# Input staging of the fused grouped convolution and mixing kernel: a phase split of x on the scalar engine with its own double buffer, planar phase layout for the rounded tiles, and a deeper load lead

A Trainium2 kernel in raw Bass, reviewed for correctness before it was run.

## The reference

~~~python
import numpy as np
import jax
import jax.numpy as jnp
def _softmax(x, axis=-1):
    return jax.nn.softmax(x, axis=axis)
def _gelu(x):
    return jax.nn.gelu(x, approximate=True)
def _silu(x):
    return jax.nn.silu(x)
def _sigmoid(x):
    return jax.nn.sigmoid(x)
def _layernorm(x, axis=-1, eps=1e-05):
    m = jnp.mean(x, axis=axis, keepdims=True)
    v = jnp.var(x, axis=axis, keepdims=True)
    return (x - m) / jnp.sqrt(v + eps)
def _scatter_add(tgt, idx, src, axis=0):
    return tgt.at[idx].add(src)
def _segment_sum(src, seg, n):
    return jax.ops.segment_sum(src, seg, n)
kernel_name = 'mk_cond_resid_d2_seqx_r2_8d22db'
def setup_inputs(seed: int=0):
    np.random.seed(seed)
    _w = jnp.asarray
    def _rec_inputs():
        import jax
        import jax.numpy as jnp
        _rk = jax.random.key(seed)
        x = -0.000125 + 0.9999 * jax.random.normal(jax.random.fold_in(_rk, 1), (64, 128, 2048), jnp.float32)
        _lenS = 128 - jax.random.randint(jax.random.fold_in(_rk, 7), (64,), 0, max(1, 128 // 4) + 1, jnp.int32)
        _lenS2 = 128 - jax.random.randint(jax.random.fold_in(_rk, 8), (64,), 0, max(1, 128 // 4) + 1, jnp.int32)
        cond_128 = 0.0061147 + 1.02565 * jax.random.normal(jax.random.fold_in(_rk, 11), (64, 128), jnp.float32)
        fside_S_0 = -0.022604 + 0.987366 * jax.random.normal(jax.random.fold_in(_rk, 12), (128,), jnp.float32)
        return (x, cond_128, fside_S_0)
    x, cond_128, fside_S_0 = _rec_inputs()
    def _L0_cond_setup():
        import jax, jax.numpy as jnp
        import numpy as np
        from jax import lax
        N, C_IN, L = (32, 128, 2048)
        C_OUT, K, GROUPS = (128, 9, 4)
        C_DIM, PAD, STRIDE = (128, 4, 1)
        key = jax.random.key(seed)
        k1, k2, k3, k4, k5 = jax.random.split(key, 5)
        x = jax.random.normal(k1, (N, C_IN, L), dtype=jnp.float32)
        c = jax.random.normal(k2, (N, C_DIM), dtype=jnp.float32)
        weight = jax.random.normal(k3, (C_OUT, C_IN // GROUPS, K), dtype=jnp.float32)
        c_weight = jax.random.normal(k4, (C_OUT, C_DIM), dtype=jnp.float32)
        bias = jax.random.normal(k5, (C_OUT,), dtype=jnp.float32)
        return {'x': x, 'c': c, 'weight': weight, 'c_weight': c_weight, 'bias': bias}
    _L0_cond_all = _L0_cond_setup()
    _L0_cond_in = {k: v for k, v in _L0_cond_all.items() if k in ('weight', 'c_weight')}
    del _L0_cond_all
    def _L1_cond_setup():
        import jax, jax.numpy as jnp
        import numpy as np
        K = 8
        T = 1.0
        D_EMBD = 128
        IN_C = 128
        OUT_C = 128
        BS = 32
        H = 2048
        HID = 128
        key = jax.random.key(seed)
        ks = jax.random.split(key, 10)
        s = lambda fan_in: 1.0 / np.sqrt(fan_in)
        return {'x': jax.random.normal(ks[0], (BS, IN_C, H), dtype=jnp.float32), 'embedding': jax.random.normal(ks[1], (BS, D_EMBD), dtype=jnp.float32), 'W0': jax.random.normal(ks[2], (D_EMBD, HID), dtype=jnp.float32) * s(D_EMBD), 'b0': jnp.zeros((HID,), dtype=jnp.float32), 'W1': jax.random.normal(ks[3], (HID, HID), dtype=jnp.float32) * s(HID), 'b1': jnp.zeros((HID,), dtype=jnp.float32), 'W2': jax.random.normal(ks[4], (HID, K), dtype=jnp.float32) * s(HID), 'b2': jnp.zeros((K,), dtype=jnp.float32), 'weight': jax.random.normal(ks[5], (K, OUT_C, IN_C, 1), dtype=jnp.float32) * s(IN_C), 'bias_k': jax.random.normal(ks[6], (K, OUT_C), dtype=jnp.float32) * 0.1}
    _L1_cond_all = _L1_cond_setup()
    _L1_cond_in = {k: v for k, v in _L1_cond_all.items() if k in ('W0', 'b0', 'W1', 'b1', 'W2', 'b2', 'weight', 'bias_k')}
    del _L1_cond_all
    return {'x': x, 'cond_128': cond_128, 'fside_S_0': fside_S_0, 'L0_cond_weight': _L0_cond_in['weight'], 'L0_cond_c_weight': _L0_cond_in['c_weight'], 'L1_cond_W0': _L1_cond_in['W0'], 'L1_cond_b0': _L1_cond_in['b0'], 'L1_cond_W1': _L1_cond_in['W1'], 'L1_cond_b1': _L1_cond_in['b1'], 'L1_cond_W2': _L1_cond_in['W2'], 'L1_cond_b2': _L1_cond_in['b2'], 'L1_cond_weight': _L1_cond_in['weight'], 'L1_cond_bias_k': _L1_cond_in['bias_k']}
def reference(x, cond_128, fside_S_0, L0_cond_weight, L0_cond_c_weight, L1_cond_W0, L1_cond_b0, L1_cond_W1, L1_cond_b1, L1_cond_W2, L1_cond_b2, L1_cond_weight, L1_cond_bias_k):
    import jax
    import jax.numpy as jnp
    def _L0_cond_ref(x, c, weight, c_weight, bias):
        import jax, jax.numpy as jnp
        import numpy as np
        from jax import lax
        N, C_IN, L = (32, 128, 2048)
        C_OUT, K, GROUPS = (128, 9, 4)
        C_DIM, PAD, STRIDE = (128, 4, 1)
        out = lax.conv_general_dilated(x, weight, window_strides=(STRIDE,), padding=[(PAD, PAD)], dimension_numbers=('NCH', 'OIH', 'NCH'), feature_group_count=GROUPS)
        ctx = jnp.einsum('nd,od->no', c, c_weight)
        out = out + ctx[:, :, None] + bias[None, :, None]
        return out
    def _L1_cond_ref(x, embedding, W0, b0, W1, b1, W2, b2, weight, bias_k):
        import jax, jax.numpy as jnp
        import numpy as np
        K = 8
        T = 1.0
        D_EMBD = 128
        IN_C = 128
        OUT_C = 128
        BS = 32
        H = 2048
        HID = 128
        h = jax.nn.gelu(embedding @ W0 + b0, approximate=False)
        h = jax.nn.gelu(h @ W1 + b1, approximate=False)
        att = jax.nn.softmax((h @ W2 + b2) / T, axis=-1)
        agg_w = jnp.einsum('bk,koi->boi', att, weight[..., 0])
        agg_b = att @ bias_k
        out = jnp.einsum('boi,bih->boh', agg_w, x) + agg_b[:, :, None]
        return out
    x = x + _L0_cond_ref(x, cond_128, L0_cond_weight, L0_cond_c_weight, fside_S_0)
    x = x + _L1_cond_ref(x, cond_128, L1_cond_W0, L1_cond_b0, L1_cond_W1, L1_cond_b1, L1_cond_W2, L1_cond_b2, L1_cond_weight, L1_cond_bias_k)
    return x
_drawn_inputs = setup_inputs
def setup_inputs(seed=0):
    import zlib
    import numpy as np
    out = dict(_drawn_inputs(seed))
    spreads = {'L1_cond_b0': (0.0, 0.627), 'L1_cond_b1': (0.0, 0.436), 'L1_cond_b2': (0.0, 0.348)}
    factors = {'L1_cond_bias_k': 33.446}
    for name, (base, spread) in spreads.items():
        noise = np.random.default_rng([zlib.crc32(name.encode()), seed]).standard_normal(out[name].shape)
        drawn = base * np.exp(spread * noise) if base else spread * noise
        out[name] = jnp.asarray(drawn.astype(out[name].dtype))
    for name, factor in factors.items():
        out[name] = (out[name] * factor).astype(out[name].dtype)
    return out
~~~

## The kernel before

This version passed the check below.

~~~python
from contextlib import ExitStack
import concourse.bass as bass
from concourse import mybir
F32 = mybir.dt.float32
F32R = mybir.dt.float32r
ALU = mybir.AluOpType
ACT = mybir.ActivationFunctionType
AX = mybir.AxisListType
P = 128
PH = 4
U = 4
Q = 32
DMA = 16
AHEAD = 3
LAG = 4
def after(sample, lag):
    n, k = sample
    return n + (k + lag) // U, (k + lag) % U
def number(sample):
    n, k = sample
    return n * U + k
def done(sample, each=1, lag=0):
    n, k = sample
    return n * (U * each) + (k + 1 + lag) * each
def buf(sample):
    return sample[1] % 2
def uses(sample):
    n, k = sample
    return n * (U // 2) + k // 2
def at_least(eng, sem, value):
    if isinstance(value, int) and value <= 0:
        return
    eng.wait_ge(sem, value)
def cond_resid_kernel(nc, x, cond, bias, conv_w, ctx_w, w0, b0, w1, b1, w2, b2, mix_w, mix_b, out):
    NS, C, T = x.shape
    CG, K = conv_w.shape[1:]
    G = C // CG
    NK = mix_b.shape[0]
    N = T // PH
    M = K + PH - 1
    ROUNDS = NS // U
    PC = NK + 1
    CONV, MIX = 3 * M, 3 * G
    STEPS = CONV + MIX
    assert C == P and CG == Q and G == PH and N == 512 and K == 2 * PH + 1 and NS % U == 0
    assert NK * NS == 512 and LAG * (G - 1) < MIX + 1
    with ExitStack() as stack:
        def sb(name, shape, dt=F32):
            return stack.enter_context(nc.sbuf_tensor(name, shape, dt))
        def sem(name):
            return stack.enter_context(nc.semaphore(name))
        def two(make, name, *args):
            return [make(f"{name}{k}", *args) for k in range(2)]
        x_in = two(sb, "x_in", [P, T])
        x_hi = two(sb, "x_hi", [P, 2, N + 2, 2], F32R)
        x_lo = two(sb, "x_lo", [P, 2, N + 2, 2], F32R)
        def x_inner(tile):
            return tile[:, :, 1:N + 1, :]
        def x_halo(tile):
            return tile[:, :, 0:N + 2:N + 1, :]
        def x_at(tile, rows, m):
            return tile[rows, m % PH // 2, m // PH:m // PH + N, m % 2]
        y_hi = two(sb, "y_hi", [P, G, N], F32R)
        y_lo = two(sb, "y_lo", [P, G, N], F32R)
        z_out = two(sb, "z_out", [P, T])
        par = [sb(f"par{k}", [P, PC]) for k in range(U)]
        mix_prod = sb("mix_prod", [P, NK, P])
        mix_sum_f = sb("mix_sum_f", [P, P])
        mix_f = sb("mix_f", [P, P])
        mix_parts = two(sb, "mix_parts", [P, 2, P], F32R)
        mix_rep = two(sb, "mix_rep", [P, G, 2, P], F32R)
        mix_dram = [nc.dram_tensor(f"mix_dram{k}", [P, 2, P], F32, kind="Internal").ap() for k in range(2)]
        cw_hi = sb("cw_hi", [P, M, P], F32R)
        cw_lo = sb("cw_lo", [P, M, P], F32R)
        cw_nat = sb("cw_nat", [P, CG, K])
        cw_rep = sb("cw_rep", [P, K, G, CG])
        wt_f = sb("wt_f", [P, K, Q])
        wt_hi = sb("wt_hi", [P, K, Q], F32R)
        wt_lo = sb("wt_lo", [P, K, Q], F32R)
        ctxw_nat = sb("ctxw_nat", [P, P])
        cond_nat = sb("cond_nat", [NS, P])
        cond_t = sb("cond_t", [P, NS])
        ctxw_t = sb("ctxw_t", [P, P])
        w0_sb = sb("w0_sb", [P, P])
        w1_sb = sb("w1_sb", [P, P])
        w2_sb = sb("w2_sb", [P, NK])
        b2_sb = sb("b2_sb", [1, NK])
        cols = sb("cols", [P, 3])
        mixb_sb = sb("mixb_sb", [NK, P])
        mixw_nat = sb("mixw_nat", [P, NK, P])
        mixw_t = sb("mixw_t", [P, NK, P])
        h1 = sb("h1", [P, NS])
        h2 = sb("h2", [P, NS])
        ident = sb("ident", [P, P])
        ones = sb("ones", [NS, P])
        logit = sb("logit", [NS, NK])
        top = sb("top", [NS, 1])
        ntop = sb("ntop", [NS, 1])
        expd = sb("expd", [NS, NK])
        total = sb("total", [NS, 1])
        inv = sb("inv", [NS, 1])
        att = sb("att", [NS, NK])
        mixb_t = sb("mixb_t", [P, NK])
        aggb_prod = sb("aggb_prod", [P, NS, NK])
        att_diag = sb("att_diag", [NS, NS, NK])
        ctx_c = sb("ctx_c", [P, NS])
        agg_b = sb("agg_b", [P, NS])
        table = sb("table", [P, NS, PC])
        ps = stack.enter_context(nc.psum_tensor("ps", [P, 8, 512], F32))
        y_ps = ps[:, 0:G, :]
        z_ps = ps[:, G:G + PH, :]
        wt_ps = ps[:, 0:3, :].rearrange("p b (k o) -> p (b k) o", k=4)
        weights_loaded = sem("weights_loaded")
        conv_w_loaded = sem("conv_w_loaded")
        ident_made = sem("ident_made")
        consts_made = sem("consts_made")
        cw_cleared = sem("cw_cleared")
        halos_cleared = sem("halos_cleared")
        taps_spread = sem("taps_spread")
        taps_turned = sem("taps_turned")
        wt_copied = sem("wt_copied")
        wt_split = sem("wt_split")
        cw_hi_placed = sem("cw_hi_placed")
        cw_lo_placed = sem("cw_lo_placed")
        cond_turned = sem("cond_turned")
        cond_copied = sem("cond_copied")
        mixw_turned = sem("mixw_turned")
        mixw_copied = sem("mixw_copied")
        mlp_mm = sem("mlp_mm")
        mlp_act = sem("mlp_act")
        soft = sem("soft")
        ctx_mm = sem("ctx_mm")
        ctx_made = sem("ctx_made")
        ctx_mix_mm = sem("ctx_mix_mm")
        att_mm = sem("att_mm")
        table_made = sem("table_made")
        x_loaded = two(sem, "x_loaded")
        x_hi_made = sem("x_hi_made")
        x_lo_made = sem("x_lo_made")
        y_ready = sem("y_ready")
        y_hi_made = sem("y_hi_made")
        y_lo_made = sem("y_lo_made")
        par_made = sem("par_made")
        prod_made = sem("prod_made")
        mix_sum = sem("mix_sum")
        mix_hi_made = sem("mix_hi_made")
        mix_made = sem("mix_made")
        mix_stored = two(sem, "mix_stored")
        mix_loaded = two(sem, "mix_loaded")
        z_ready = sem("z_ready")
        z_read = sem("z_read")
        z_stored = two(sem, "z_stored")
        def exists(sample):
            n, _ = sample
            return not isinstance(n, int) or 0 <= n < ROUNDS
        def is_sample(s, b):
            return isinstance(s[0], int) and number(s) == b
        def pipeline(eng, slot):
            last = ROUNDS - 1
            for k in range(U):
                slot((0, k))
            with eng.Fori(1, last) as n:
                for k in range(U):
                    slot((n, k))
            for s in range(U * last, NS + 2):
                slot((s // U, s % U))
        block = stack.enter_context(nc.Block())
        @block.sync
        def _(sp):
            def ahead(*values):
                for v in values:
                    if not isinstance(v, int):
                        sp.compute_val(v)
                return values
            def load(s):
                if not exists(s):
                    return
                b, taken = ahead(number(s), done(s, lag=-2))
                at_least(sp, x_lo_made, taken)
                sp.dma_start(x_in[buf(s)][:, :], x[b, :, :]).then_inc(x_loaded[buf(s)], DMA)
            def store_mix(s):
                if not exists(s):
                    return
                b = buf(s)
                made, taken = ahead(done(s), DMA * G * uses(s))
                sp.wait_ge(mix_made, made)
                at_least(sp, mix_loaded[b], taken)
                sp.dma_start(mix_dram[b][:, :, :], mix_parts[b][:, :, :].bitcast(F32)).then_inc(mix_stored[b], DMA)
            def load_mix(s):
                if not exists(s):
                    return
                b = buf(s)
                stored, mixed = ahead(DMA * (uses(s) + 1), done(s, PH, lag=-2))
                sp.wait_ge(mix_stored[b], stored)
                at_least(sp, z_ready, mixed)
                for r in range(PH):
                    sp.dma_start(mix_rep[b][Q * r:Q * r + Q, :, :, :].bitcast(F32).rearrange("c g h o -> c g (h o)"),
                                 mix_dram[b].rearrange("(g c) h o -> c g (h o)", g=G)).then_inc(mix_loaded[b], DMA)
            def store(s):
                if not exists(s):
                    return
                b, read = ahead(number(s), done(s, 2))
                sp.wait_ge(z_read, read)
                sp.dma_start(out[b, :, :], z_out[buf(s)][:, :]).then_inc(z_stored[buf(s)], DMA)
            sp.dma_start(cw_nat[:, :, :], conv_w[:, :, :]).then_inc(conv_w_loaded, DMA)
            load((0, 0))
            for to, of in (
                (cond_nat[:, :], cond[:, :]),
                (ctxw_nat[:, :], ctx_w[:, :]),
                (w0_sb[:, :], w0[:, :]),
                (cols[:, 0:1], bias.rearrange("(c a) -> c a", a=1)),
                (cols[:, 1:2], b0.rearrange("(c a) -> c a", a=1)),
                (cols[:, 2:3], b1.rearrange("(c a) -> c a", a=1)),
                (mixb_sb[:, :], mix_b[:, :]),
                (w1_sb[:, :], w1[:, :]),
                (w2_sb[:, :], w2[:, :]),
                (b2_sb[:, :], b2.rearrange("(a k) -> a k", a=1)),
                (mixw_nat[:, :, :], mix_w.rearrange("k o i a -> o k (i a)")),
            ):
                sp.dma_start(to, of).then_inc(weights_loaded, DMA)
            load((0, 1))
            load((0, 2))
            def slot(s):
                load(after(s, AHEAD))
                store_mix(s)
                store(after(s, -2))
                load_mix(s)
            pipeline(sp, slot)
            sp.wait_ge(z_stored[0], DMA * (NS // 2))
            sp.wait_ge(z_stored[1], DMA * (NS // 2))
        @block.tensor
        def _(pe):
            pe.wait_ge(ident_made, 2)
            pe.wait_ge(taps_spread, 1)
            for k in range(K):
                mm = pe.matmul(ps[:, k // 4, k % 4 * P:k % 4 * P + P],
                               cw_rep[:, k, :, :].rearrange("o q c -> o (q c)"), ident[:, :],
                               start=True, stop=k != K // 2)
                if k == K // 2:
                    mm = pe.matmul(ps[:, k // 4, k % 4 * P:k % 4 * P + P], ident[:, :], ident[:, :],
                                   start=False, stop=True)
            mm.then_inc(taps_turned, 1)
            def turn_cond():
                pe.wait_ge(weights_loaded, DMA * 11)
                pe.transpose(ps[:, 4, 0:NS], cond_nat[:, :], ident[0:NS, 0:NS])
                pe.transpose(ps[:, 4, 3 * P:3 * P + NK], mixb_sb[:, :], ident[0:NK, 0:NK])
                pe.transpose(ps[:, 4, P:2 * P], ctxw_nat[:, :], ident[:, :]).then_inc(cond_turned, 1)
            def first_layer():
                pe.wait_ge(cond_copied, 3)
                pe.matmul(ps[:, 5, 0:NS], w0_sb[:, :], cond_t[:, :], start=True, stop=True).then_inc(mlp_mm, 1)
                pe.matmul(ps[:, 4, 0:NS], ctxw_t[:, :], cond_t[:, :], start=True, stop=True).then_inc(ctx_mm, 1)
            def turn_mixw():
                for k in range(NK):
                    mm = pe.transpose(ps[:, 6 + k // 4, k % 4 * P:k % 4 * P + P], mixw_nat[:, k, :], ident[:, :])
                mm.then_inc(mixw_turned, 1)
            def second_layer():
                pe.wait_ge(mlp_act, 1)
                pe.matmul(ps[:, 5, 0:NS], w1_sb[:, :], h1[:, :], start=True, stop=True).then_inc(mlp_mm, 1)
            def third_layer():
                pe.wait_ge(mlp_act, 2)
                pe.wait_ge(consts_made, 1)
                pe.matmul(ps[0:NS, 5, 0:NK], h2[:, :], w2_sb[:, :], start=True, stop=False)
                pe.matmul(ps[0:NS, 5, 0:NK], ones[0:1, 0:NS], b2_sb[:, :], start=False, stop=True).then_inc(mlp_mm, 1)
            def context_mixed():
                pe.wait_ge(mixw_copied, 1)
                pe.wait_ge(ctx_made, 1)
                for k in range(NK):
                    mm = pe.matmul(ps[:, 6, k * NS:(k + 1) * NS], mixw_t[:, k, :], ctx_c[:, :], start=True, stop=True)
                mm.then_inc(ctx_mix_mm, 1)
            def attention():
                pe.wait_ge(soft, 7)
                pe.matmul(ps[:, 7, :], ones[:, :], att_diag[:, :, :].rearrange("p s k -> p (s k)"),
                          start=True, stop=True).then_inc(att_mm, 1)
            between = {4: (turn_cond,), 10: (first_layer, turn_mixw), 20: (second_layer,), 28: (third_layer,),
                       32: (context_mixed,), 44: (attention,)}
            def conv_step(s, g, i):
                if not exists(s):
                    return
                rows = slice(Q * g, Q * g + Q)
                if i == 0:
                    if g == 0:
                        pe.wait_ge(x_lo_made, done(s))
                    at_least(pe, y_lo_made, done(s, G, lag=-2) + g + 1)
                m, term = i // 3, i % 3
                w, xx = ((cw_hi, x_hi), (cw_lo, x_hi), (cw_hi, x_lo))[term]
                mm = pe.matmul(y_ps[:, g, :], w[rows, m, :], x_at(xx[buf(s)], rows, m),
                               start=i == 0, stop=i == CONV - 1)
                if i == CONV - 1:
                    mm.then_inc(y_ready, 1)
            def mix_step(s, r, i):
                if not exists(s):
                    return
                rows = slice(Q * r, Q * r + Q)
                if i == 0:
                    if r == 0:
                        pe.wait_ge(y_lo_made, done(s, G))
                        pe.wait_ge(mix_loaded[buf(s)], DMA * G * (uses(s) + 1))
                    at_least(pe, z_read, done(s, 2, lag=-2) + r // 2 + 1)
                g, term = i // 3, i % 3
                h, yy = ((0, y_hi), (1, y_hi), (0, y_lo))[term]
                mm = pe.matmul(z_ps[:, r, :], mix_rep[buf(s)][rows, g, h, :], yy[buf(s)][rows, g, :],
                               start=i == 0, stop=i == MIX - 1)
                if i == MIX - 1:
                    mm.then_inc(z_ready, 1)
            def step(s, t, i):
                if i < CONV:
                    conv_step(s, t, i)
                else:
                    mix_step(after(s, -1), t, i - CONV)
            def slot(s):
                for i in range(STEPS):
                    if is_sample(s, 0) and i in between:
                        for part in between[i]:
                            part()
                    for t in range(PH):
                        if i >= LAG * t:
                            step(s, t, i - LAG * t)
                        else:
                            step(after(s, -1), t, i - LAG * t + STEPS)
            pe.wait_ge(cw_hi_placed, PH)
            pe.wait_ge(cw_lo_placed, PH)
            pe.wait_ge(halos_cleared, 4)
            pipeline(pe, slot)
        def copy_taps(eng, groups, write):
            eng.wait_ge(taps_turned, 1)
            for g in groups:
                rows = slice(Q * g, Q * g + Q)
                write(wt_f[rows, :, :], wt_ps[rows, 0:K, Q * g:Q * g + Q]).then_inc(wt_copied, 1)
        @block.scalar
        def _(act):
            def round_y(s, g):
                if not exists(s):
                    return
                act.wait_ge(y_ready, done(s, G, lag=-1) + g + 1)
                if g == 0:
                    at_least(act, z_ready, done(s, PH, lag=-2))
                nc.scalar.activation(y_hi[buf(s)][:, g, :], y_ps[:, g, :], ACT.Copy).then_inc(y_hi_made, 1)
            def take_z(s, h):
                if not exists(s):
                    return
                act.wait_ge(z_ready, done(s, PH, lag=-1) + 2 * h + 2)
                if h == 0:
                    act.wait_ge(par_made, done(s))
                    at_least(act, z_stored[buf(s)], DMA * uses(s))
                pair = slice(2 * h, 2 * h + 2)
                nc.scalar.activation(z_out[buf(s)][:, :].rearrange("c (n q) -> c q n", q=PH)[:, pair, :], z_ps[:, pair, :],
                                     ACT.Identity, bias=par[s[1]][:, NK:NK + 1]).then_inc(z_read, 1)
            def copy(o, i):
                return nc.scalar.activation(o, i, ACT.Copy)
            copy_taps(act, (2, 3), copy)
            act.wait_ge(wt_split, 1)
            act.wait_ge(cw_cleared, 1)
            for r in range(PH):
                copy(cw_hi[:, r:r + K, Q * r:Q * r + Q], wt_hi[:, :, :].bitcast(F32)).then_inc(cw_hi_placed, 1)
            act.wait_ge(weights_loaded, DMA * 11)
            act.wait_ge(mlp_mm, 1)
            nc.scalar.activation(h1[:, :], ps[:, 5, 0:NS], ACT.Gelu, bias=cols[:, 1:2]).then_inc(mlp_act, 1)
            act.wait_ge(mlp_mm, 2)
            nc.scalar.activation(h2[:, :], ps[:, 5, 0:NS], ACT.Gelu, bias=cols[:, 2:3]).then_inc(mlp_act, 1)
            act.wait_ge(soft, 3)
            nc.scalar.activation(expd[:, :], logit[:, :], ACT.Exp, bias=ntop[:, 0:1]).then_inc(mlp_act, 1)
            def slot(s):
                take_z(after(s, -2), 0)
                take_z(after(s, -2), 1)
                for g in range(G):
                    round_y(s, g)
            pipeline(act, slot)
        @block.vector
        def _(dve):
            def round_x(s):
                if not exists(s):
                    return
                dve.wait_ge(x_loaded[buf(s)], DMA * (uses(s) + 1))
                at_least(dve, y_ready, done(s, G, lag=-2))
                nc.vector.tensor_copy(x_inner(x_hi[buf(s)]), x_in[buf(s)][:, :].rearrange("p (n h e) -> p h n e", h=2, e=2)).then_inc(x_hi_made, 1)
            def rest_x(s):
                if not exists(s):
                    return
                dve.wait_ge(x_hi_made, done(s))
                nc.vector.tensor_tensor(x_inner(x_lo[buf(s)]), x_in[buf(s)][:, :].rearrange("p (n h e) -> p h n e", h=2, e=2),
                                        x_inner(x_hi[buf(s)]).bitcast(F32), ALU.subtract).then_inc(x_lo_made, 1)
            def rest_y(s, g):
                if not exists(s):
                    return
                dve.wait_ge(y_hi_made, done(s, G, lag=-1) + g + 1)
                if g == 0:
                    at_least(dve, z_ready, done(s, PH, lag=-2))
                nc.vector.tensor_tensor(y_lo[buf(s)][:, g, :], y_ps[:, g, :], y_hi[buf(s)][:, g, :].bitcast(F32),
                                        ALU.subtract).then_inc(y_lo_made, 1)
            dve.wait_ge(conv_w_loaded, DMA)
            nc.vector.tensor_copy(cw_rep[:, :, :, :],
                                  cw_nat[:, :, :].rearrange("o c k -> o k c").unsqueeze(2)
                                  .broadcast_to([P, K, G, CG])).then_inc(taps_spread, 1)
            copy_taps(dve, (0, 1), nc.vector.tensor_copy)
            dve.wait_ge(wt_copied, PH)
            nc.vector.tensor_copy(wt_hi[:, :, :], wt_f[:, :, :]).then_inc(wt_split, 1)
            dve.wait_ge(wt_split, 1)
            nc.vector.tensor_tensor(wt_lo[:, :, :], wt_f[:, :, :], wt_hi[:, :, :].bitcast(F32),
                                    ALU.subtract).then_inc(wt_split, 1)
            dve.wait_ge(wt_split, 2)
            dve.wait_ge(cw_cleared, 2)
            for r in range(PH):
                nc.vector.tensor_copy(cw_lo[:, r:r + K, Q * r:Q * r + Q], wt_lo[:, :, :].bitcast(F32)
                                      ).then_inc(cw_lo_placed, 1)
            round_x((0, 0))
            rest_x((0, 0))
            dve.wait_ge(cond_turned, 1)
            nc.vector.tensor_copy(cond_t[:, :], ps[:, 4, 0:NS]).then_inc(cond_copied, 1)
            nc.vector.tensor_copy(ctxw_t[:, :], ps[:, 4, P:2 * P]).then_inc(cond_copied, 1)
            nc.vector.tensor_copy(mixb_t[:, :], ps[:, 4, 3 * P:3 * P + NK]).then_inc(cond_copied, 1)
            round_x((0, 1))
            dve.wait_ge(ctx_mm, 1)
            nc.vector.tensor_scalar(ctx_c[:, :], ps[:, 4, 0:NS], cols[:, 0:1], None, ALU.add).then_inc(ctx_made, 1)
            dve.wait_ge(mixw_turned, 1)
            nc.vector.tensor_copy(mixw_t[:, :, :].rearrange("i k o -> i (k o)"),
                                  ps[:, 6:8, :].rearrange("i b n -> i (b n)")).then_inc(mixw_copied, 1)
            dve.wait_ge(mlp_mm, 3)
            nc.vector.tensor_copy(logit[:, :], ps[0:NS, 5, 0:NK]).then_inc(soft, 1)
            dve.wait_ge(soft, 1)
            nc.vector.tensor_reduce(top[:, :], logit[:, :], AX.X, ALU.max).then_inc(soft, 1)
            dve.wait_ge(soft, 2)
            nc.vector.tensor_scalar(ntop[:, :], top[:, :], -1.0, None, ALU.mult).then_inc(soft, 1)
            dve.wait_ge(mlp_act, 3)
            nc.vector.tensor_reduce(total[:, :], expd[:, :], AX.X, ALU.add).then_inc(soft, 1)
            dve.wait_ge(soft, 4)
            nc.vector.reciprocal(inv[:, :], total[:, :]).then_inc(soft, 1)
            dve.wait_ge(soft, 5)
            nc.vector.tensor_scalar(att[:, :], expd[:, :], inv[:, 0:1], None, ALU.mult).then_inc(soft, 1)
            dve.wait_ge(soft, 6)
            nc.vector.tensor_tensor(att_diag[:, :, :], ident[0:NS, 0:NS].unsqueeze(2).broadcast_to([NS, NS, NK]),
                                    att[:, :].unsqueeze(1).broadcast_to([NS, NS, NK]), ALU.mult).then_inc(soft, 1)
            rest_x((0, 1))
            dve.wait_ge(att_mm, 1)
            nc.vector.tensor_copy(table[:, :, 0:NK], ps[:, 7, :].rearrange("p (s k) -> p s k", k=NK)
                                  ).then_inc(table_made, 1)
            dve.wait_ge(ctx_mix_mm, 1)
            nc.vector.tensor_tensor(aggb_prod[:, :, :], ps[:, 6, :].rearrange("p (k s) -> p s k", k=NK),
                                    mixb_t[:, :].unsqueeze(1).broadcast_to([P, NS, NK]),
                                    ALU.add).then_inc(table_made, 1)
            dve.wait_ge(table_made, 2)
            nc.vector.tensor_tensor(aggb_prod[:, :, :], aggb_prod[:, :, :], table[:, :, 0:NK],
                                    ALU.mult).then_inc(table_made, 1)
            dve.wait_ge(table_made, 3)
            nc.vector.tensor_reduce(agg_b[:, :], aggb_prod[:, :, :], AX.X, ALU.add).then_inc(table_made, 1)
            dve.wait_ge(table_made, 4)
            nc.vector.tensor_tensor(table[:, :, NK:NK + 1].rearrange("p s a -> p (s a)"), agg_b[:, :],
                                    ctx_c[:, :], ALU.add).then_inc(table_made, 1)
            def slot(s):
                if not is_sample(s, 0):
                    round_x(after(s, 1))
                    rest_x(after(s, 1))
                for g in range(G):
                    rest_y(s, g)
            pipeline(dve, slot)
        @block.gpsimd
        def _(pool):
            nc.gpsimd.memset(ident[:, :], 0.0).then_inc(ident_made, 1)
            pool.wait_ge(ident_made, 1)
            nc.gpsimd.affine_select(out=ident[:, :], in_=ident[:, :], compare_op=ALU.not_equal, fill=1.0,
                                    base=0, pattern=[[-1, P]], channel_multiplier=1).then_inc(ident_made, 1)
            for part in (cw_hi, cw_lo):
                nc.gpsimd.memset(part[:, :, :].bitcast(F32), 0.0).then_inc(cw_cleared, 1)
            for part in (x_hi, x_lo):
                for k in range(2):
                    nc.gpsimd.memset(x_halo(part[k]).bitcast(F32), 0.0).then_inc(halos_cleared, 1)
            nc.gpsimd.memset(ones[:, :], 1.0).then_inc(consts_made, 1)
            def mix_matrix(s):
                if not exists(s):
                    return
                at_least(pool, z_read, done(s, 2, lag=-U))
                nc.gpsimd.tensor_copy(par[s[1]][:, :], table[:, number(s), :]).then_inc(par_made, 1)
                pool.wait_ge(par_made, done(s))
                for k in range(0, NK, NK // 2):
                    ks = slice(k, k + NK // 2)
                    nc.gpsimd.tensor_tensor(mix_prod[:, ks, :], mixw_t[:, ks, :],
                                            par[s[1]][:, ks].unsqueeze(2).broadcast_to([P, NK // 2, P]),
                                            ALU.mult).then_inc(prod_made, 1)
                pool.wait_ge(prod_made, done(s, 2))
                for n, half in enumerate((4, 2)):
                    nc.gpsimd.tensor_tensor(mix_prod[:, 0:half, :], mix_prod[:, 0:half, :],
                                            mix_prod[:, half:2 * half, :], ALU.add).then_inc(mix_sum, 1)
                    pool.wait_ge(mix_sum, done(s, 3, lag=-1) + n + 1)
                nc.gpsimd.tensor_tensor(mix_sum_f[:, :], mix_prod[:, 0, :], mix_prod[:, 1, :],
                                        ALU.add).then_inc(mix_sum, 1)
                pool.wait_ge(mix_sum, done(s, 3))
                nc.gpsimd.tensor_tensor(mix_f[:, :], mix_sum_f[:, :], ident[:, :], ALU.add)
                at_least(pool, mix_stored[buf(s)], DMA * uses(s))
                nc.gpsimd.tensor_tensor(mix_parts[buf(s)][:, 0, :], mix_sum_f[:, :], ident[:, :],
                                        ALU.add).then_inc(mix_hi_made, 1)
                pool.wait_ge(mix_hi_made, done(s))
                nc.gpsimd.tensor_tensor(mix_parts[buf(s)][:, 1, :], mix_f[:, :],
                                        mix_parts[buf(s)][:, 0, :].bitcast(F32),
                                        ALU.subtract).then_inc(mix_made, 1)
                pool.wait_ge(mix_made, done(s))
            pool.wait_ge(table_made, 5)
            pool.wait_ge(mixw_copied, 1)
            pipeline(pool, mix_matrix)
_INS = ["x", "cond_128", "fside_S_0", "L0_cond_weight", "L0_cond_c_weight", "L1_cond_W0", "L1_cond_b0",
        "L1_cond_W1", "L1_cond_b1", "L1_cond_W2", "L1_cond_b2", "L1_cond_weight", "L1_cond_bias_k"]
def kernel(**inputs):
    import numpy as np
    import concourse.bacc as bacc
    from concourse.bass_utils import run_bass_kernel_spmd
    nc = bacc.Bacc("TRN2", target_bir_lowering=False, num_devices=1)
    arrays, args = {}, []
    for name in _INS:
        a = np.ascontiguousarray(inputs[name])
        arrays[f"in_{name}_dram"] = a
        args.append(nc.dram_tensor(f"in_{name}_dram", a.shape, mybir.dt.from_np(a.dtype), kind="ExternalInput").ap())
    shape = inputs["x"].shape
    args.append(nc.dram_tensor("out_dram", shape, F32, kind="ExternalOutput").ap())
    cond_resid_kernel(nc, *args)
    r = run_bass_kernel_spmd(nc, [arrays], core_ids=[0])
    return r.results[0]["out_dram"]
~~~

## The change

Each loaded sample is reordered once by the scalar engine from interleaved time order into four contiguous phases in `x_ph`. The vector engine's rounding and remainder passes, and the matmul's moving operand, then read unit-stride rows instead of strided ones. `x_in` is released as soon as the split is done, tracked by the new semaphore `x_split_ph`, so the load runs four samples ahead instead of three. The two rounded tiles `x_hi` and `x_lo` take the matching layout `[P, PH, N + 2]`.

~~~diff
--- before.py
+++ after.py
@@ -10,9 +10,9 @@
 PH = 4
 U = 4
 Q = 32
 DMA = 16
-AHEAD = 3
+AHEAD = 4
 LAG = 4
 def after(sample, lag):
     n, k = sample
     return n + (k + lag) // U, (k + lag) % U
@@ -51,16 +51,17 @@
             return stack.enter_context(nc.semaphore(name))
         def two(make, name, *args):
             return [make(f"{name}{k}", *args) for k in range(2)]
         x_in = two(sb, "x_in", [P, T])
-        x_hi = two(sb, "x_hi", [P, 2, N + 2, 2], F32R)
-        x_lo = two(sb, "x_lo", [P, 2, N + 2, 2], F32R)
+        x_ph = two(sb, "x_ph", [P, PH, N])
+        x_hi = two(sb, "x_hi", [P, PH, N + 2], F32R)
+        x_lo = two(sb, "x_lo", [P, PH, N + 2], F32R)
         def x_inner(tile):
-            return tile[:, :, 1:N + 1, :]
+            return tile[:, :, 1:N + 1]
         def x_halo(tile):
-            return tile[:, :, 0:N + 2:N + 1, :]
+            return tile[:, :, 0:N + 2:N + 1]
         def x_at(tile, rows, m):
-            return tile[rows, m % PH // 2, m // PH:m // PH + N, m % 2]
+            return tile[rows, m % PH, m // PH:m // PH + N]
         y_hi = two(sb, "y_hi", [P, G, N], F32R)
         y_lo = two(sb, "y_lo", [P, G, N], F32R)
         z_out = two(sb, "z_out", [P, T])
         par = [sb(f"par{k}", [P, PC]) for k in range(U)]
@@ -134,8 +135,9 @@
         ctx_mix_mm = sem("ctx_mix_mm")
         att_mm = sem("att_mm")
         table_made = sem("table_made")
         x_loaded = two(sem, "x_loaded")
+        x_split_ph = sem("x_split_ph")
         x_hi_made = sem("x_hi_made")
         x_lo_made = sem("x_lo_made")
         y_ready = sem("y_ready")
         y_hi_made = sem("y_hi_made")
@@ -175,9 +177,9 @@
             def load(s):
                 if not exists(s):
                     return
                 b, taken = ahead(number(s), done(s, lag=-2))
-                at_least(sp, x_lo_made, taken)
+                at_least(sp, x_split_ph, taken)
                 sp.dma_start(x_in[buf(s)][:, :], x[b, :, :]).then_inc(x_loaded[buf(s)], DMA)
             def store_mix(s):
                 if not exists(s):
                     return
@@ -219,8 +221,9 @@
             ):
                 sp.dma_start(to, of).then_inc(weights_loaded, DMA)
             load((0, 1))
             load((0, 2))
+            load((0, 3))
             def slot(s):
                 load(after(s, AHEAD))
                 store_mix(s)
                 store(after(s, -2))
@@ -327,8 +330,15 @@
                 rows = slice(Q * g, Q * g + Q)
                 write(wt_f[rows, :, :], wt_ps[rows, 0:K, Q * g:Q * g + Q]).then_inc(wt_copied, 1)
         @block.scalar
         def _(act):
+            def split_phases(s):
+                if not exists(s):
+                    return
+                act.wait_ge(x_loaded[buf(s)], DMA * (uses(s) + 1))
+                at_least(act, x_lo_made, done(s, lag=-2))
+                nc.scalar.activation(x_ph[buf(s)][:, :, :], x_in[buf(s)][:, :].rearrange("c (n q) -> c q n", q=PH),
+                                     ACT.Copy).then_inc(x_split_ph, 1)
             def round_y(s, g):
                 if not exists(s):
                     return
                 act.wait_ge(y_ready, done(s, G, lag=-1) + g + 1)
@@ -346,8 +356,9 @@
                 nc.scalar.activation(z_out[buf(s)][:, :].rearrange("c (n q) -> c q n", q=PH)[:, pair, :], z_ps[:, pair, :],
                                      ACT.Identity, bias=par[s[1]][:, NK:NK + 1]).then_inc(z_read, 1)
             def copy(o, i):
                 return nc.scalar.activation(o, i, ACT.Copy)
+            split_phases((0, 0))
             copy_taps(act, (2, 3), copy)
             act.wait_ge(wt_split, 1)
             act.wait_ge(cw_cleared, 1)
             for r in range(PH):
@@ -358,27 +369,29 @@
             act.wait_ge(mlp_mm, 2)
             nc.scalar.activation(h2[:, :], ps[:, 5, 0:NS], ACT.Gelu, bias=cols[:, 2:3]).then_inc(mlp_act, 1)
             act.wait_ge(soft, 3)
             nc.scalar.activation(expd[:, :], logit[:, :], ACT.Exp, bias=ntop[:, 0:1]).then_inc(mlp_act, 1)
+            split_phases((0, 1))
             def slot(s):
                 take_z(after(s, -2), 0)
                 take_z(after(s, -2), 1)
+                split_phases(after(s, 2))
                 for g in range(G):
                     round_y(s, g)
             pipeline(act, slot)
         @block.vector
         def _(dve):
             def round_x(s):
                 if not exists(s):
                     return
-                dve.wait_ge(x_loaded[buf(s)], DMA * (uses(s) + 1))
+                dve.wait_ge(x_split_ph, done(s))
                 at_least(dve, y_ready, done(s, G, lag=-2))
-                nc.vector.tensor_copy(x_inner(x_hi[buf(s)]), x_in[buf(s)][:, :].rearrange("p (n h e) -> p h n e", h=2, e=2)).then_inc(x_hi_made, 1)
+                nc.vector.tensor_copy(x_inner(x_hi[buf(s)]), x_ph[buf(s)][:, :, :]).then_inc(x_hi_made, 1)
             def rest_x(s):
                 if not exists(s):
                     return
                 dve.wait_ge(x_hi_made, done(s))
-                nc.vector.tensor_tensor(x_inner(x_lo[buf(s)]), x_in[buf(s)][:, :].rearrange("p (n h e) -> p h n e", h=2, e=2),
+                nc.vector.tensor_tensor(x_inner(x_lo[buf(s)]), x_ph[buf(s)][:, :, :],
                                         x_inner(x_hi[buf(s)]).bitcast(F32), ALU.subtract).then_inc(x_lo_made, 1)
             def rest_y(s, g):
                 if not exists(s):
                     return
~~~

## The check

The check is the build for the chip, then a run in the instruction-level simulator with its race detector on. The run must end, and the outputs must be finite and agree with the reference within bounds. The ways it can end:

A. it passes
B. a data race: two accesses to the same memory (SBUF, PSUM or DRAM) that nothing orders, a PSUM bank conflict among them
C. a semaphore race: a wait that different increments can meet, or an increment or clear that is not ordered with a wait and can change what the wait sees
D. deadlock or hang: instructions wait on each other for ever, whether the build finds the cycle, the simulator stops, or the run times out
E. NaN or inf turns up in an output or on the way
F. wrong values: finite, but they differ from the reference by more than the check allows
G. a read of memory that was never written or still holds another tile's data, or an access out of bounds
H. the build refuses the kernel: no space, an operand or instruction that the hardware rules do not allow, or a check of the builder such as low-precision accumulation
I. the chip stops the program with an error

## The review, before the run

**Layout.** The convolution needs phase `m % PH` shifted by `m // PH`. The new `x_at` returns `tile[rows, m % PH, m // PH:m // PH + N]`. `x_inner` covers 1..N and `x_halo` covers columns 0 and N+1 of each of the four phases. The split reads `"c (n q) -> c q n"`, the view `take_z` already writes through, so phase q, column n holds x[4n+q]. The values match the old `(h e)` split. Shapes agree at [128, 4, 512].

**Space.** `x_ph` adds 16 KiB per partition and `x_hi`/`x_lo` keep their size (8224 bytes per buffer). The total is about 168 KiB, under the roughly 208 KiB the Trainium skill's SBUF page gives as usable.

**`x_in` reuse.** `load` waits `x_split_ph` for `done(s, lag=-2)`, so sample s-2 has been split before its buffer is overwritten. The split waits for `x_loaded[buf(s)]`, so at most one load per semaphore is in flight. Safe.

**`x_ph` reuse.** The scalar engine writes it and the vector engine reads it twice. The split waits `x_lo_made` for s-2, and `rest_x` itself follows `x_hi_made`, so both reads are over. The readers wait `x_split_ph`, through `round_x`. Safe.

**`x_hi`/`x_lo` against the matmuls.** The `y_ready` and `x_lo_made` waits are unchanged.

**Steady state.** In slot s, SP's `load(s+4)` needs the split of s+2, made in ACT slot s after `take_z(s-2)`. That needs PE's mix of s-2, `mix_rep` loaded in SP slot s-2, and z of s-4 stored in the same SP slot. The split of s+2 needs its load (SP slot s-2) and `x_lo` of s (DVE slot s-1). Within slot s, SP waits for ACT and ACT for PE, whose last mix steps of s-2 come at the start of its slot s; the rest of these waits point to earlier slots, so there is no cycle.

**Prologue.** This is the place that deserves the least trust. The semaphore behind `round_x` has changed from a DMA count to an ACT count, but the order of the DVE prologue has not changed.

- ACT order: `split_phases((0, 0))`, tap copies, `cw_hi` placement, h1, h2, `act.wait_ge(soft, 3)`, Exp, then `split_phases((0, 1))`. Until Exp has been issued, `x_split_ph` stands at 1.
- DVE order: `round_x((0, 0))`, `rest_x((0, 0))`, the three copies after `cond_turned`, then `round_x((0, 1))`. Only later come `logit`, `top` and `ntop`, which raise `soft` to 1, 2 and 3.
- `round_x((0, 1))` runs `dve.wait_ge(x_split_ph, done(s))`. With n=0, k=1 that is 0 + (1+1) = 2.

DVE therefore waits for `x_split_ph` = 2, which only ACT's second split supplies. ACT reaches that split only after `soft` = 3, which only DVE supplies, further down its own stream. Each engine runs its stream in order and no other engine increments either semaphore. The cycle is closed.

The old code waited on `x_loaded[1]` here, which SP satisfies alone, so the early `round_x((0, 1))` was harmless.

The rest pile up behind this. SP issues `load((0, 2))` at count 1, then stops in `load((0, 3))`, which needs 2. PE gets through `third_layer` and stops in `context_mixed` on `mixw_copied`. Pool waits on `table_made` 5.

**Anything earlier?** Sample 0's split needs only its load, and `round_x((0, 0))` needs count 1. Taps, transposes and the first layers proceed as before. No unordered access appears before the stall. The new activation is a plain fp32 SBUF-to-SBUF Copy with three-dimensional patterns, so a build refusal is unlikely. Rounding numerics are unchanged.

Moving `split_phases((0, 1))` ahead of the `soft` wait, for example beside the first split, would break the cycle.

Chances: A 2%, B 1%, C 1%, D 93%, E 0.5%, F 0.5%, G 0.5%, H 1.5%, I 0%.

Forecast: D

## The result

The version deadlocked.

~~~text
DeadlockException: Deadlock detected!
simulate(): machine quiescent with 19 timeline(s) still parked — deadlock:
  core 0 I-2907: parked on SemWait { wait: SyncWait { sync_type: semaphore, id: 118, ant_name: Some("soft"), wait_mode: sem_ge_imm, wait_value: Some(3), wait_reg: None }, receive_overhead_ns: 8 }
  core 0 I-2909: parked on DeviceAcquire { device: Engine { engine: Activation, component: WAIT_STAGE }, role: OTHER, parts: DeviceParts { mask: 65535, mode: 0 } }
  core 0 I-2911: parked on DeviceAcquire { device: Engine { engine: Activation, component: WAIT_STAGE }, role: OTHER, parts: DeviceParts { mask: 65535, mode: 0 } }
  core 0 I-3235: parked on SemWait { wait: SyncWait { sync_type: semaphore, id: 126, ant_name: Some("x_split_ph"), wait_mode: sem_ge_imm, wait_value: Some(2), wait_reg: None }, receive_overhead_ns: 7 }
  core 0 I-3237: parked on DeviceAcquire { device: Engine { engine: DVE, component: WAIT_STAGE }, role: OTHER, parts: DeviceParts { mask: 65535, mode: 0 } }
  core 0 I-3239: parked on DeviceAcquire { device: Engine { engine: DVE, component: WAIT_STAGE }, role: OTHER, parts: DeviceParts { mask: 65535, mode: 0 } }
  core 0 I-3241: parked on DeviceAcquire { device: Engine { engine: DVE, component: WAIT_STAGE }, role: OTHER, parts: DeviceParts { mask: 65535, mode: 0 } }
  core 0 I-3243: parked on DeviceAcquire { device: Engine { engine: DVE, component: WAIT_STAGE }, role: OTHER, parts: DeviceParts { mask: 65535, mode: 0 } }
  core 0 I-3245: parked on DeviceAcquire { device: Engine { engine: DVE, component: WAIT_STAGE }, role: OTHER, parts: DeviceParts { mask: 65535, mode: 0 } }
  core 0 I-3247: parked on DeviceAcquire { device: Engine { engine: DVE, component: WAIT_STAGE }, role: OTHER, parts: DeviceParts { mask: 65535, mode: 0 } }
  core 0 I-3249: parked on DeviceAcquire { device: Engine { engine: DVE, component: WAIT_STAGE }, role: OTHER, parts: DeviceParts { mask: 65535, mode: 0 } }
  core 0 I-3251: parked on DeviceAcquire { device: Engine { engine: DVE, component: WAIT_STAGE }, role: OTHER, parts: DeviceParts { mask: 65535, mode: 0 } }
  core 0 I-3259: parked on DeviceAcquire { device: Engine { engine: DVE, component: ISSUE_QUEUE }, role: OTHER, parts: DeviceParts { mask: 65535, mode: 0 } }
  core 0 I-3498: parked on SemWait { wait: SyncWait { sync_type: semaphore, id: 123, ant_name: Some("table_made"), wait_mode: sem_ge_imm, wait_value: Some(5), wait_reg: None }, receive_overhead_ns: 8 }
  core 0 I-463: parked on SemWait { wait: SyncWait { sync_type: semaphore,
~~~

## The repair

A later version passed the same check. Against the failing version:

~~~diff
--- before.py
+++ after.py
@@ -363,6 +363,7 @@
             act.wait_ge(cw_cleared, 1)
             for r in range(PH):
                 copy(cw_hi[:, r:r + K, Q * r:Q * r + Q], wt_hi[:, :, :].bitcast(F32)).then_inc(cw_hi_placed, 1)
+            split_phases((0, 1))
             act.wait_ge(weights_loaded, DMA * 11)
             act.wait_ge(mlp_mm, 1)
             nc.scalar.activation(h1[:, :], ps[:, 5, 0:NS], ACT.Gelu, bias=cols[:, 1:2]).then_inc(mlp_act, 1)
@@ -370,7 +371,6 @@
             nc.scalar.activation(h2[:, :], ps[:, 5, 0:NS], ACT.Gelu, bias=cols[:, 2:3]).then_inc(mlp_act, 1)
             act.wait_ge(soft, 3)
             nc.scalar.activation(expd[:, :], logit[:, :], ACT.Exp, bias=ntop[:, 0:1]).then_inc(mlp_act, 1)
-            split_phases((0, 1))
             def slot(s):
                 take_z(after(s, -2), 0)
                 take_z(after(s, -2), 1)
~~~

## Which parts matter

Each of these was run through the same check:

- only the part of the repair at lines 366 to 366 (from `act.wait_ge(weights_loaded, DMA * 11)`) of the failing version: failed with a data race ("RaceCondition: Single-core race (core 0) / READ(x_in1) without proper synchronization with prior op WRITE(x_in1) that updates x_loaded1 to 32, but this READ only waited on x_loaded1 >= 16. The prior op is SDMA packets on HWDGE queue of SP (qSPDynamicHW) engines 0,1,2,3,4,5,6,7,8,9,10,11,12,13,14,15 (#15 on engine 0). / Prior Instruction I-69 :  SP DMACopy wait:S[x_split_ph]>=2 out=[dt.float32@x_in1_set:[[2048, 128], [1, 2048]]] in=[dt.float32@in_x_dram_set+786432:[[2048, 128], [1, 2048]]] queue=qSPDynamicHW mode=Copy oob_is_err=True cce_op=AluOpType.bypa")
- only the part of the repair at lines 373 to 373 (from `split_phases((0, 1))`) of the failing version: deadlocked, as before

## Why

The fault is the place of `split_phases((0, 1))` in the scalar engine's prologue, taken together with the new wait in `round_x`.

Scalar engine, in code order: `split_phases((0, 0))`, the tap copies, four copies into `cw_hi`, the two Gelu activations, `act.wait_ge(soft, 3)` with the Exp, and then `split_phases((0, 1))`. Only the two splits increment `x_split_ph` in this prologue, so before the second one the semaphore stands at 1.

Vector engine, in code order: `round_x((0, 0))`, `rest_x((0, 0))`, the three copies after `cond_turned`, `round_x((0, 1))`, and only later the writes of `logit`, `top` and `ntop`, which raise `soft` to 1, 2 and 3.

The change replaced the wait on `x_loaded` in `round_x` with `dve.wait_ge(x_split_ph, done(s))`. For (0, 1) that value is 0·4 + (1 + 1) = 2.

So the vector engine stops at `round_x((0, 1))` for an increment that sits behind the scalar engine's `soft` wait. The scalar engine stops at that wait for increments that sit behind `round_x((0, 1))`. Each engine runs its stream in order, and nothing else increments either semaphore, so neither moves. Before the change the vector engine waited there on a DMA count that SP alone supplies.

The tool text shows both ends. I-2907 is parked on `soft` with value 3, and I-2909 and I-2911 are parked on the Activation wait stage. I-3235 is parked on `x_split_ph` with value 2, eight DVE instructions after it are parked on DVE's own wait stage, and I-3259 on DVE's issue queue. I-3498, parked on `table_made` with value 5, fits Pool's wait before its pipeline. It is a consequence, since the vector engine makes the table further down.

The repair moves `split_phases((0, 1))` to just after the `cw_hi` copies. What precedes it there (the waits on `x_loaded[0]`, `taps_turned`, `wt_split` and `cw_cleared`) needs nothing behind `round_x((0, 1))`. The split's own wait is `x_loaded[1]` at 16. Its wait on `x_lo_made` has value 0 and is skipped. The count of 2 can now arrive before the vector engine needs it, which cures the cycle rather than hiding it.

Both halves of the move are needed, as the partial runs show.

- With the insertion alone a race was reported in place of the deadlock. The call then stands twice. After the first copy `x_split_ph` reaches 2, and SP's `load((0, 3))` may overwrite `x_in[1]`. I-69 is that load: its wait is `x_split_ph` at 2 and its source offset 786432 is 3·128·2048. It takes `x_loaded1` to 32, while the second copy of the split reads `x_in1` having waited only for 16. That race is a product of the duplicate call, not a second fault of the failing version.
- With the deletion alone the run deadlocked as before. The count of 2 then lies still further down the scalar stream, in the first slot of the pipeline, behind the same `soft` wait.

The planar layout of `x_hi` and `x_lo`, the `x_ph` buffers and `AHEAD = 4` stayed in the version that passed, so they are not the cause.

The printed message is cut off in the fifteenth of nineteen timelines, in the middle of I-463, so it does not settle where every other engine stood. Placing the second split directly beside the first would also break the cycle by the code order; that was not run.

## On a chip

Yes, the chip would hang too. The cycle lies in two in-order instruction streams and two semaphores, as the code shows. The Trainium skill's page on debugging hangs names an unsatisfiable set of semaphore waits as a cause of hangs, which end in an execution timeout; no run on a chip is shown.

## The review in hindsight

The forecast was right. The deciding step was to write out the prologues of ACT and DVE side by side and put a number on the changed wait: "With n=0, k=1 that is 0 + (1+1) = 2." It then found that ACT reaches the next increment only after `soft` = 3, and that DVE raises `soft` only after that wait.

The tool's two main parked waits, `soft` at 3 and `x_split_ph` at 2, are the ones the review named, and Pool's `table_made` at 5 is there too. Its statement that SP stops in `load((0, 3))` on count 2 fits I-69 of the partial run. Where PE stopped is not confirmed by the visible part of the message.

The proposed cure, moving the second split ahead of the `soft` wait, is what the repair does, at a slightly later place than the example given. Its steady-state and buffer-reuse checks are consistent with the repaired version passing.

## What to carry to other kernels

When a compute engine's stage is put between a DMA and its reader, the reader's wait on the DMA becomes a wait on that engine's position in its own stream. List the prologues of the two engines side by side, with the semaphore value at each line, and check that no engine waits early for something the other does only after waiting back. When the producing call is moved, remove it from its old place: here the duplicate turned the deadlock into a race, because the first call's increment had already freed the buffer.
